# A change to a kernel

A Trainium2 kernel in Tile for eight cores. Each change is traced through the code before it is run; then its result is given, and at the end why.

## The inputs

From the reference program:

~~~python
kernel_name = 'mk_adj_resnorm_d2_adj_r2_2b12ed'
_drawn_inputs = setup_float32
def setup_float32(seed: int=0):
    np.random.seed(seed)
    _w = jnp.asarray
    def _rec_inputs():
        import jax
        import jax.numpy as jnp
        _gk = jax.random.key(0)
        x = -0.000929 + 1 * jax.random.normal(jax.random.fold_in(_gk, 1), (2048, 128), jnp.float32)
        _w = (1.0 + jnp.arange(2048, dtype=jnp.float32)) ** (-0.5)
        _w = _w / _w.mean()
        _pij = jnp.clip(0.000976562 * _w[:, None] * _w[None, :], 0.0, 1.0)
        _a = jax.random.uniform(jax.random.fold_in(_gk, 2), (2048, 2048)) < _pij
        _a = jnp.logical_or(_a, jnp.eye(2048, dtype=bool))
        _af = _a.astype(jnp.float32)
        _af = _af * jax.random.uniform(jax.random.fold_in(_gk, 3), (2048, 2048), jnp.float32, 0.05, 1)
        adj = _af
        return (x, adj)
    x, adj = _rec_inputs()
    def _L0_gnn_setup():
        import jax, jax.numpy as jnp
        import numpy as np
        N = 4096
        D = 128
        key = jax.random.key(0)
        kx, ka, kw1, kw2 = jax.random.split(key, 4)
        x = jax.random.normal(kx, (N, D), dtype=jnp.float32)
        A = jax.random.uniform(ka, (N, N), dtype=jnp.float32)
        s = 0.05
        W1 = jax.random.normal(kw1, (D, D), dtype=jnp.float32) * s
        b1 = jnp.zeros((D,), dtype=jnp.float32)
        W2 = jax.random.normal(kw2, (D, D), dtype=jnp.float32) * s
        b2 = jnp.zeros((D,), dtype=jnp.float32)
        return {'x': x, 'A': A, 'W1': W1, 'b1': b1, 'W2': W2, 'b2': b2}
    _L0_gnn_all = _L0_gnn_setup()
    _L0_gnn_in = {k: v for k, v in _L0_gnn_all.items() if k in ('W1', 'b1', 'W2', 'b2')}
    del _L0_gnn_all
    def _L1_gnn_setup():
        import jax, jax.numpy as jnp
        import numpy as np
        N = 4096
        F_IN = 128
        FILTERS = 128
        EDGE_PROB = 0.004
        key = jax.random.key(0)
        k_x, k_a, k_w1, k_w2, k_w3 = jax.random.split(key, 5)
        x = jax.random.normal(k_x, (N, F_IN), dtype=jnp.float32)
        A = (jax.random.uniform(k_a, (N, N)) < EDGE_PROB).astype(jnp.float32)
        scale = 1.0 / np.sqrt(F_IN)
        W1 = jax.random.normal(k_w1, (F_IN, FILTERS), dtype=jnp.float32) * scale
        W2 = jax.random.normal(k_w2, (F_IN, FILTERS), dtype=jnp.float32) * scale
        W3 = jax.random.normal(k_w3, (F_IN, FILTERS), dtype=jnp.float32) * scale
        return {'x': x, 'A': A, 'W1': W1, 'W2': W2, 'W3': W3}
    _L1_gnn_all = _L1_gnn_setup()
    _L1_gnn_in = {k: v for k, v in _L1_gnn_all.items() if k in ('W1', 'W2', 'W3')}
    del _L1_gnn_all
    return {'x': x, 'adj': adj, 'L0_gnn_W1': _L0_gnn_in['W1'], 'L0_gnn_b1': _L0_gnn_in['b1'], 'L0_gnn_W2': _L0_gnn_in['W2'], 'L0_gnn_b2': _L0_gnn_in['b2'], 'L1_gnn_W1': _L1_gnn_in['W1'], 'L1_gnn_W2': _L1_gnn_in['W2'], 'L1_gnn_W3': _L1_gnn_in['W3']}
def setup_float32(seed=0):
    import zlib
    import numpy as np
    out = dict(_drawn_inputs(seed))
    spreads = {'L0_gnn_b1': (0.0, 0.1), 'L0_gnn_b2': (0.0, 0.1)}
    factors = {}
    for name, (base, spread) in spreads.items():
        noise = np.random.default_rng([zlib.crc32(name.encode()), seed]).standard_normal(out[name].shape)
        drawn = base * np.exp(spread * noise) if base else spread * noise
        out[name] = jnp.asarray(drawn.astype(out[name].dtype))
    for name, factor in factors.items():
        out[name] = (out[name] * factor).astype(out[name].dtype)
    return out
def setup_inputs():
    return {k: jnp.asarray(v).astype(jnp.bfloat16) for k, v in setup_float32(0).items()}
~~~

## The kernel

This version passes the check below.

~~~python
import concourse.bass as bass
from concourse import mybir
from concourse.masks import make_identity
BF = mybir.dt.bfloat16
F32 = mybir.dt.float32
ACT = mybir.ActivationFunctionType
ALU = mybir.AluOpType
ENG = mybir.EngineType
GROUPS = [list(range(8))]
P = 128
F = 128
def input_shard_spec():
    return {}
def kernel(tc, ins, outs):
    nc = tc.nc
    x, adj, out = ins["x"], ins["adj"], outs[0]
    a_src = adj[:, :].rearrange("(t p r) j -> t p r j", t=2, r=8)
    x_src = x[:, :].rearrange("(t p r) f -> t p r f", t=2, r=8)
    o_dst = out[:, :].rearrange("(t p r) f -> t p r f", t=2, r=8)
    with (
        tc.sbuf_pool(name="const", bufs=1) as cp,
        tc.sbuf_pool(name="work", bufs=1) as wp,
        tc.psum_pool(name="ptr", bufs=3) as ptr,
        tc.psum_pool(name="pmm", bufs=1) as pmm,
    ):
        every = {}
        mine = {}
        for n in ("h", "y", "s1", "s2", "o"):
            for t in range(2):
                every[n, t] = wp.tile([P, 8, F], BF, name=f"ev_{n}{t}")
                mine[n, t] = wp.tile([P, F], BF, name=f"mi_{n}{t}")
        with (
            tc.collective(replica_groups=GROUPS, shared_outs=[e[:] for e in every.values()], sems=len(every)) as cc,
            tc.manual_schedule(engines={ENG.PE, ENG.DVE, ENG.Activation, ENG.SP, ENG.Pool}),
        ):
            sem = dict(zip(every, cc.sems))
            junk = cp.tile([P, 512], BF, name="junk")
            nc.vector.memset(junk[:], 0.0)
            ones = cp.tile([1, P], BF, name="ones")
            nc.vector.memset(ones[:], 1.0)
            jps = pmm.tile([P, 512], F32, name="jps")
            def warm(n, cols=128):
                for _ in range(n):
                    nc.tensor.matmul(jps[:, :cols], junk[:, :P], junk[:, :cols], start=True, stop=True)
            xs = [cp.tile([P, 8, F], BF, name=f"xs{c}") for c in range(2)]
            anat = {(t, c): cp.tile([P, 1024], BF, name=f"anat{t}{c}") for t in range(2) for c in range(2)}
            w = {n: cp.tile([F, F], BF, name=n) for n in ins if "_W" in n}
            b = {n: cp.tile([1, F], BF, name=n) for n in ins if "_b" in n}
            xown = cp.tile([P, 2, F], BF, name="xown")
            for c in range(2):
                nc.scalar.dma_start(out=xs[c][:], in_=x_src[c])
            pid = nc.sync.partition_id()
            for t in range(2):
                for c in range(2):
                    nc.sync.dma_start(out=anat[t, c][:], in_=a_src[t, :, bass.ds(pid, 1), c * 1024:(c + 1) * 1024].squeeze(1))
                    if (t, c) == (0, 1):
                        nc.sync.dma_start(out=w["L0_gnn_W1"][:], in_=ins["L0_gnn_W1"][:, :])
                        nc.sync.dma_start(out=b["L0_gnn_b1"][:], in_=ins["L0_gnn_b1"][:].unsqueeze(0))
            nc.sync.dma_start(out=w["L0_gnn_W2"][:], in_=ins["L0_gnn_W2"][:, :])
            nc.sync.dma_start(out=b["L0_gnn_b2"][:], in_=ins["L0_gnn_b2"][:].unsqueeze(0))
            for i in range(1, 4):
                nc.sync.dma_start(out=w[f"L1_gnn_W{i}"][:], in_=ins[f"L1_gnn_W{i}"][:, :])
            for t in range(2):
                nc.sync.dma_start(out=xown[:, t, :], in_=x_src[t, :, bass.ds(pid, 1), :].squeeze(1))
            epst = {}
            for e in (1e-5, 9e-5):
                epst[e] = cp.tile([P, 1], F32, name=f"eps{len(epst)}")
                nc.vector.memset(epst[e][:], e)
            jact = cp.tile([P, 1], F32, name="jact")
            nc.scalar.activation(jact[:], epst[1e-5][:], ACT.Sqrt)
            ident = cp.tile([P, P], BF, name="ident")
            make_identity(nc, ident[:])
            ident3 = cp.tile([P, P], BF, name="ident3")
            nc.vector.tensor_scalar_mul(ident3[:], ident[:], 3.0)
            warm(8, 512)
            at = {(t, c): cp.tile([P, 8, P], BF, name=f"at{t}{c}") for t in range(2) for c in range(2)}
            def transposes(t, c):
                for h in range(2):
                    pt = ptr.tile([P, 4, P], BF, name="pt")
                    for k in range(4):
                        blk = anat[t, c][:].rearrange("p (j r) -> p r j", r=8)[:, h * 4 + k, :]
                        nc.tensor.transpose(pt[:, k, :], blk, ident[:])
                    dst = at[t, c][:, 4 * h:4 * h + 4, :]
                    if h == 0:
                        nc.vector.tensor_copy(dst, pt[:])
                    else:
                        nc.scalar.copy(dst, pt[:])
            acc = {}
            def acc_tiles():
                for t in range(2):
                    acc[t] = pmm.tile([P, P], F32, name=f"acc{t}")
            def part(v, t, c, transposed):
                for r in range(8):
                    a, s = at[t, c][:, r, :], v[:, r, :]
                    nc.tensor.matmul(acc[t][:], s if transposed else a, a if transposed else s, start=c == 0 and r == 0, stop=c == 1 and r == 7)
            def evac(t, dst):
                if t == 0:
                    nc.vector.tensor_copy(dst, acc[t][:])
                else:
                    nc.scalar.copy(dst, acc[t][:])
            def to_sb(t, name):
                s = wp.tile([P, P], BF, name=f"{name}{t}")
                evac(t, s[:])
                return s
            wps = {}
            def bias_mm(t, layer):
                wps[t] = pmm.tile([P, F], F32, name=f"wps{t}")
                nc.tensor.matmul(wps[t][:], ones[:], b[f"L0_gnn_b{layer}"][:], start=True, stop=False)
            def w_mm(t, layer, s):
                nc.tensor.matmul(wps[t][:], s[:], w[f"L0_gnn_W{layer}"][:], start=False, stop=True)
            def send(n, t):
                inc = cc.remote_dma_broadcast_einops(every[n, t][:], mine[n, t][:], remote_sem=sem[n, t], repeat="R p f -> S p R f")
                cc.wait_inc(sem[n, t], inc, acquire=[every[n, t][:]])
            class LN:
                def __init__(self, n, t, src, dst, eps):
                    self.src, self.dst, self.eps = src, dst, eps
                    self.st = wp.tile([P, 6], F32, name=f"st{n}{t}")
                    self.mv = wp.tile([P, 2], F32, name=f"mv{n}{t}")
                    self.rs = wp.tile([P, 1], F32, name=f"rs{n}{t}")
                def stats(self):
                    nc.vector.bn_stats(self.st[:], self.src)
                def aggr(self):
                    nc.vector.bn_aggr(self.mv[:], self.st[:])
                    nc.scalar.activation(self.rs[:], self.mv[:, 1:2], ACT.Sqrt, bias=epst[self.eps][:])
                def recip(self):
                    nc.vector.reciprocal(self.rs[:], self.rs[:])
                def apply(self):
                    nc.vector.tensor_scalar(self.dst, self.src, self.mv[:, 0:1], self.rs[:], op0=ALU.subtract, op1=ALU.mult)
            acc_tiles()
            transposes(0, 0)
            warm(4)
            part(xs[0], 0, 0, True)
            transposes(0, 1)
            bias_mm(0, 1)
            bias_mm(1, 1)
            part(xs[1], 0, 1, True)
            ax0 = to_sb(0, "ax")
            transposes(1, 0)
            w_mm(0, 1, ax0)
            nc.vector.tensor_scalar_max(mine["h", 0][:], wps[0][:], 0.0)
            send("h", 0)
            part(xs[0], 1, 0, True)
            transposes(1, 1)
            warm(4)
            part(xs[1], 1, 1, True)
            ax1 = to_sb(1, "ax")
            warm(3)
            w_mm(1, 1, ax1)
            nc.vector.tensor_scalar_max(mine["h", 1][:], wps[1][:], 0.0)
            send("h", 1)
            warm(20)
            acc_tiles()
            bias_mm(0, 2)
            bias_mm(1, 2)
            part(every["h", 0], 0, 0, True)
            part(every["h", 0], 1, 0, True)
            part(every["h", 1], 0, 1, True)
            ah0 = to_sb(0, "ah")
            part(every["h", 1], 1, 1, True)
            ah1 = to_sb(1, "ah")
            w_mm(0, 2, ah0)
            warm(4)
            w_mm(1, 2, ah1)
            z = {t: wp.tile([P, F], F32, name=f"z{t}") for t in range(2)}
            ln = {t: LN("y", t, z[t][:], mine["y", t][:], 1e-5) for t in range(2)}
            def res(t):
                nc.vector.scalar_tensor_tensor(z[t][:], wps[t][:], 0.0, xown[:, t, :], op0=ALU.max, op1=ALU.add)
            res(0)
            ln[0].stats()
            res(1)
            ln[0].aggr()
            ln[1].stats()
            ln[0].recip()
            ln[1].aggr()
            ln[0].apply()
            send("y", 0)
            ln[1].recip()
            ln[1].apply()
            send("y", 1)
            warm(40)
            def step(src, dst):
                acc_tiles()
                part(every[src, 0], 0, 0, False)
                part(every[src, 0], 1, 0, False)
                part(every[src, 1], 0, 1, False)
                part(every[src, 1], 1, 1, False)
                for t in range(2):
                    evac(t, mine[dst, t][:])
                    send(dst, t)
            def side(n, i):
                pt = ptr.tile([P, 4, P], BF, name="pt")
                s = wp.tile([P, 2, P], BF, name=f"{n}T")
                for t in range(2):
                    nc.tensor.transpose(pt[:, t, :], mine[n, t][:], ident[:])
                nc.scalar.copy(s[:], pt[:, 0:2, :])
                warm(6)
                for t in range(2):
                    nc.tensor.matmul(wps[t][:], s[:, t, :], w[f"L1_gnn_W{i}"][:], start=False, stop=False)
            step("y", "s1")
            for t in range(2):
                wps[t] = pmm.tile([P, F], F32, name=f"wps{t}")
                nc.tensor.matmul(wps[t][:], ident3[:], mine["y", t][:], start=True, stop=False)
            warm(4)
            side("s1", 1)
            step("s1", "s2")
            warm(6)
            side("s2", 2)
            acc_tiles()
            part(every["s2", 0], 0, 0, True)
            part(every["s2", 0], 1, 0, True)
            part(every["s2", 1], 0, 1, True)
            s30 = to_sb(0, "s3")
            part(every["s2", 1], 1, 1, True)
            s31 = to_sb(1, "s3")
            for t, s in ((0, s30), (1, s31)):
                nc.tensor.matmul(wps[t][:], s[:], w["L1_gnn_W3"][:], start=False, stop=True)
            ln = {t: LN("o", t, wps[t][:], mine["o", t][:], 9e-5) for t in range(2)}
            ln[0].stats()
            ln[0].aggr()
            ln[1].stats()
            ln[0].recip()
            ln[1].aggr()
            ln[0].apply()
            send("o", 0)
            ln[1].recip()
            ln[1].apply()
            send("o", 1)
            for t in range(2):
                nc.sync.dma_start(out=o_dst[t], in_=every["o", t][:])
~~~

## The check

Each version is built for the chip and then run in the instruction-level simulator with its race detector on. The run must end, and the outputs must be finite and agree with the reference within bounds. A version can fail by a data race, a semaphore race, a deadlock, NaN or inf, wrong values, a read of memory that it has not written, or a refusal by the build. The simulator fills memory that was never written with NaN and refuses most reads of bytes that still belong to an earlier tile. Tile gives a tile its slot at its first write; tiles of one tag take their slots in the order in which the code first writes them, while other ready work may be reordered; a deadlock over slots is found when the kernel is built. The race detector takes semaphore waits and drains, with what follows from them, as order. Queue order serves between TensorE's matmuls and transposes, except in the row-tile case below; on another engine it does not order a compute instruction's write after an earlier compute instruction's read, whatever the distance. It also counts as data races, when nothing orders them, two engines on one PSUM bank and 32-partition quadrant, reads included; two matmuls from different row tiles of one tiling mode into one bank and quadrant; and two Pool instructions in which different Q7 cores both read or both write the same 16 partitions, the cores being counted from each operand's start partition. A wait on an engine's compute instruction covers its earlier compute instructions. Most reads of SBUF or PSUM bytes last written under another tensor's name are refused, padding included.

## Change 1, to the kernel above

~~~diff
--- before.py
+++ after.py
@@ -9,6 +9,7 @@
 GROUPS = [list(range(8))]
 P = 128
 F = 128
+H = 64
 def input_shard_spec():
     return {}
 def kernel(tc, ins, outs):
@@ -20,15 +21,21 @@
     with (
         tc.sbuf_pool(name="const", bufs=1) as cp,
         tc.sbuf_pool(name="work", bufs=1) as wp,
-        tc.psum_pool(name="ptr", bufs=3) as ptr,
+        tc.psum_pool(name="ptr", bufs=2) as ptr,
         tc.psum_pool(name="pmm", bufs=1) as pmm,
     ):
         every = {}
         mine = {}
-        for n in ("h", "y", "s1", "s2", "o"):
-            for t in range(2):
+        for t in range(2):
+            for n in ("h", "o"):
                 every[n, t] = wp.tile([P, 8, F], BF, name=f"ev_{n}{t}")
                 mine[n, t] = wp.tile([P, F], BF, name=f"mi_{n}{t}")
+            for n in ("u", "t", "v"):
+                for h in range(2):
+                    every[n, t, h] = wp.tile([P, 8, H], BF, name=f"ev_{n}{t}{h}")
+                    if n == "u":
+                        continue
+                    mine[n, t, h] = wp.tile([P, H], BF, name=f"mi_{n}{t}{h}")
         with (
             tc.collective(replica_groups=GROUPS, shared_outs=[e[:] for e in every.values()], sems=len(every)) as cc,
             tc.manual_schedule(engines={ENG.PE, ENG.DVE, ENG.Activation, ENG.SP, ENG.Pool}),
@@ -38,10 +45,14 @@
             nc.vector.memset(junk[:], 0.0)
             ones = cp.tile([1, P], BF, name="ones")
             nc.vector.memset(ones[:], 1.0)
-            jps = pmm.tile([P, 512], F32, name="jps")
-            def warm(n, cols=128):
+            bank_no = [0]
+            def bank(i, name, cols=F):
+                bank_no[0] += 1
+                return pmm.tile([P, cols], F32, name=f"{name}_{bank_no[0]}", tag=f"bank{i}")
+            def warm(n, cols=128, i=5):
+                jps = bank(i, "jps", cols)
                 for _ in range(n):
-                    nc.tensor.matmul(jps[:, :cols], junk[:, :P], junk[:, :cols], start=True, stop=True)
+                    nc.tensor.matmul(jps[:], junk[:, :P], junk[:, :cols], start=True, stop=True)
             xs = [cp.tile([P, 8, F], BF, name=f"xs{c}") for c in range(2)]
             anat = {(t, c): cp.tile([P, 1024], BF, name=f"anat{t}{c}") for t in range(2) for c in range(2)}
             w = {n: cp.tile([F, F], BF, name=n) for n in ins if "_W" in n}
@@ -53,11 +64,11 @@
             for t in range(2):
                 for c in range(2):
                     nc.sync.dma_start(out=anat[t, c][:], in_=a_src[t, :, bass.ds(pid, 1), c * 1024:(c + 1) * 1024].squeeze(1))
-                    if (t, c) == (0, 1):
-                        nc.sync.dma_start(out=w["L0_gnn_W1"][:], in_=ins["L0_gnn_W1"][:, :])
-                        nc.sync.dma_start(out=b["L0_gnn_b1"][:], in_=ins["L0_gnn_b1"][:].unsqueeze(0))
-            nc.sync.dma_start(out=w["L0_gnn_W2"][:], in_=ins["L0_gnn_W2"][:, :])
-            nc.sync.dma_start(out=b["L0_gnn_b2"][:], in_=ins["L0_gnn_b2"][:].unsqueeze(0))
+            for i in range(1, 3):
+                nc.sync.dma_start(out=w[f"L0_gnn_W{i}"][:], in_=ins[f"L0_gnn_W{i}"][:, :])
+                nc.sync.dma_start(out=b[f"L0_gnn_b{i}"][:], in_=ins[f"L0_gnn_b{i}"][:].unsqueeze(0))
+            b2col = cp.tile([P, 1], BF, name="b2col")
+            nc.sync.dma_start(out=b2col[:], in_=ins["L0_gnn_b2"][:].unsqueeze(1))
             for i in range(1, 4):
                 nc.sync.dma_start(out=w[f"L1_gnn_W{i}"][:], in_=ins[f"L1_gnn_W{i}"][:, :])
             for t in range(2):
@@ -86,34 +97,29 @@
                     else:
                         nc.scalar.copy(dst, pt[:])
             acc = {}
-            def acc_tiles():
-                for t in range(2):
-                    acc[t] = pmm.tile([P, P], F32, name=f"acc{t}")
-            def part(v, t, c, transposed):
+            wps = {}
+            def part(v, t, c):
                 for r in range(8):
-                    a, s = at[t, c][:, r, :], v[:, r, :]
-                    nc.tensor.matmul(acc[t][:], s if transposed else a, a if transposed else s, start=c == 0 and r == 0, stop=c == 1 and r == 7)
-            def evac(t, dst):
-                if t == 0:
-                    nc.vector.tensor_copy(dst, acc[t][:])
-                else:
-                    nc.scalar.copy(dst, acc[t][:])
+                    nc.tensor.matmul(acc[t][:], v[:, r, :], at[t, c][:, r, :], start=c == 0 and r == 0, stop=c == 1 and r == 7)
             def to_sb(t, name):
                 s = wp.tile([P, P], BF, name=f"{name}{t}")
-                evac(t, s[:])
+                if t == 0:
+                    nc.vector.tensor_copy(s[:], acc[t][:])
+                else:
+                    nc.scalar.copy(s[:], acc[t][:])
                 return s
-            wps = {}
             def bias_mm(t, layer):
-                wps[t] = pmm.tile([P, F], F32, name=f"wps{t}")
+                wps[t] = bank(2 + t, "wps")
                 nc.tensor.matmul(wps[t][:], ones[:], b[f"L0_gnn_b{layer}"][:], start=True, stop=False)
             def w_mm(t, layer, s):
                 nc.tensor.matmul(wps[t][:], s[:], w[f"L0_gnn_W{layer}"][:], start=False, stop=True)
-            def send(n, t):
-                inc = cc.remote_dma_broadcast_einops(every[n, t][:], mine[n, t][:], remote_sem=sem[n, t], repeat="R p f -> S p R f")
-                cc.wait_inc(sem[n, t], inc, acquire=[every[n, t][:]])
+            def send(*key, src=None):
+                src = mine[key][:] if src is None else src
+                inc = cc.remote_dma_broadcast_einops(every[key][:], src, remote_sem=sem[key], repeat="R p f -> S p R f")
+                cc.wait_inc(sem[key], inc, acquire=[every[key][:]])
             class LN:
-                def __init__(self, n, t, src, dst, eps):
-                    self.src, self.dst, self.eps = src, dst, eps
+                def __init__(self, n, t, src, eps):
+                    self.src, self.eps = src, eps
                     self.st = wp.tile([P, 6], F32, name=f"st{n}{t}")
                     self.mv = wp.tile([P, 2], F32, name=f"mv{n}{t}")
                     self.rs = wp.tile([P, 1], F32, name=f"rs{n}{t}")
@@ -124,47 +130,75 @@
                     nc.scalar.activation(self.rs[:], self.mv[:, 1:2], ACT.Sqrt, bias=epst[self.eps][:])
                 def recip(self):
                     nc.vector.reciprocal(self.rs[:], self.rs[:])
-                def apply(self):
-                    nc.vector.tensor_scalar(self.dst, self.src, self.mv[:, 0:1], self.rs[:], op0=ALU.subtract, op1=ALU.mult)
-            acc_tiles()
+                def apply(self, dst):
+                    nc.vector.tensor_scalar(dst, self.src, self.mv[:, 0:1], self.rs[:], op0=ALU.subtract, op1=ALU.mult)
+            for t in range(2):
+                acc[t] = bank(t, "acc")
             transposes(0, 0)
-            warm(4)
-            part(xs[0], 0, 0, True)
             transposes(0, 1)
+            part(xs[0], 0, 0)
+            transposes(1, 0)
+            part(xs[1], 0, 1)
+            ax0 = to_sb(0, "ax")
+            transposes(1, 1)
+            part(xs[0], 1, 0)
             bias_mm(0, 1)
             bias_mm(1, 1)
-            part(xs[1], 0, 1, True)
-            ax0 = to_sb(0, "ax")
-            transposes(1, 0)
             w_mm(0, 1, ax0)
             nc.vector.tensor_scalar_max(mine["h", 0][:], wps[0][:], 0.0)
             send("h", 0)
-            part(xs[0], 1, 0, True)
-            transposes(1, 1)
-            warm(4)
-            part(xs[1], 1, 1, True)
+            part(xs[1], 1, 1)
             ax1 = to_sb(1, "ax")
             warm(3)
             w_mm(1, 1, ax1)
             nc.vector.tensor_scalar_max(mine["h", 1][:], wps[1][:], 0.0)
             send("h", 1)
-            warm(20)
-            acc_tiles()
+            cmat = cp.tile([P, P], BF, name="cmat")
+            nc.vector.tensor_scalar_add(cmat[:], ident[:], -1.0 / F)
+            w3p = bank(4, "w3p")
+            nc.tensor.matmul(w3p[:], cmat[:], w["L1_gnn_W3"][:], start=True, stop=True)
+            w3c = cp.tile([P, F], BF, name="w3c")
+            nc.scalar.copy(w3c[:], w3p[:])
+            b2f = cp.tile([P, 1], F32, name="b2f")
+            nc.scalar.copy(b2f[:], b2col[:])
+            def flip(src, name):
+                pt = ptr.tile([P, 4, P], BF, name="pt")
+                s = wp.tile([P, 2, P], BF, name=name)
+                for t in range(2):
+                    nc.tensor.transpose(pt[:, t, :], src(t), ident[:])
+                nc.scalar.copy(s[:], pt[:, 0:2, :])
+                return s
+            xT = flip(lambda t: xown[:, t, :], "xT")
+            for t in range(2):
+                acc[t] = bank(t, "acc")
+            part(every["h", 0], 0, 0)
+            part(every["h", 0], 1, 0)
             bias_mm(0, 2)
             bias_mm(1, 2)
-            part(every["h", 0], 0, 0, True)
-            part(every["h", 0], 1, 0, True)
-            part(every["h", 1], 0, 1, True)
+            part(every["h", 1], 0, 1)
             ah0 = to_sb(0, "ah")
-            part(every["h", 1], 1, 1, True)
+            part(every["h", 1], 1, 1)
             ah1 = to_sb(1, "ah")
-            w_mm(0, 2, ah0)
-            warm(4)
-            w_mm(1, 2, ah1)
             z = {t: wp.tile([P, F], F32, name=f"z{t}") for t in range(2)}
-            ln = {t: LN("y", t, z[t][:], mine["y", t][:], 1e-5) for t in range(2)}
+            y = {t: wp.tile([P, F], BF, name=f"y{t}") for t in range(2)}
+            rT = {t: wp.tile([P, P], BF, name=f"rT{t}") for t in range(2)}
+            wt = {t: bank(t, "wt") for t in range(2)}
+            up = {}
+            for t, ah in ((0, ah0), (1, ah1)):
+                w_mm(t, 2, ah)
+                nc.tensor.matmul(wt[t][:], w["L0_gnn_W2"][:], ah[:], start=True, stop=True)
+            ln = {t: LN("y", t, z[t][:], 1e-5) for t in range(2)}
             def res(t):
                 nc.vector.scalar_tensor_tensor(z[t][:], wps[t][:], 0.0, xown[:, t, :], op0=ALU.max, op1=ALU.add)
+                nc.scalar.activation(rT[t][:], wt[t][:], ACT.Relu, bias=b2f[:])
+                up[t] = bank(4 + t, "up")
+                nc.tensor.matmul(up[t][:], xT[:, t, :], w3c[:], start=True, stop=False)
+                nc.tensor.matmul(up[t][:], rT[t][:], w3c[:], start=False, stop=True)
+            mu = {t: wp.tile([P, F], BF, name=f"mu{t}") for t in range(2)}
+            def u_out(t):
+                nc.vector.tensor_scalar_mul(mu[t][:], up[t][:], ln[t].rs[:])
+                for h in range(2):
+                    send("u", t, h, src=mu[t][:, h * H:(h + 1) * H])
             res(0)
             ln[0].stats()
             res(1)
@@ -172,58 +206,47 @@
             ln[1].stats()
             ln[0].recip()
             ln[1].aggr()
-            ln[0].apply()
-            send("y", 0)
+            u_out(0)
             ln[1].recip()
-            ln[1].apply()
-            send("y", 1)
-            warm(40)
-            def step(src, dst):
-                acc_tiles()
-                part(every[src, 0], 0, 0, False)
-                part(every[src, 0], 1, 0, False)
-                part(every[src, 1], 0, 1, False)
-                part(every[src, 1], 1, 1, False)
-                for t in range(2):
-                    evac(t, mine[dst, t][:])
-                    send(dst, t)
-            def side(n, i):
-                pt = ptr.tile([P, 4, P], BF, name="pt")
-                s = wp.tile([P, 2, P], BF, name=f"{n}T")
-                for t in range(2):
-                    nc.tensor.transpose(pt[:, t, :], mine[n, t][:], ident[:])
-                nc.scalar.copy(s[:], pt[:, 0:2, :])
-                warm(6)
-                for t in range(2):
-                    nc.tensor.matmul(wps[t][:], s[:, t, :], w[f"L1_gnn_W{i}"][:], start=False, stop=False)
-            step("y", "s1")
-            for t in range(2):
-                wps[t] = pmm.tile([P, F], F32, name=f"wps{t}")
-                nc.tensor.matmul(wps[t][:], ident3[:], mine["y", t][:], start=True, stop=False)
-            warm(4)
-            side("s1", 1)
-            step("s1", "s2")
-            warm(6)
-            side("s2", 2)
-            acc_tiles()
-            part(every["s2", 0], 0, 0, True)
-            part(every["s2", 0], 1, 0, True)
-            part(every["s2", 1], 0, 1, True)
-            s30 = to_sb(0, "s3")
-            part(every["s2", 1], 1, 1, True)
-            s31 = to_sb(1, "s3")
-            for t, s in ((0, s30), (1, s31)):
-                nc.tensor.matmul(wps[t][:], s[:], w["L1_gnn_W3"][:], start=False, stop=True)
-            ln = {t: LN("o", t, wps[t][:], mine["o", t][:], 9e-5) for t in range(2)}
+            u_out(1)
+            for t in range(2):
+                ln[t].apply(y[t][:])
+            warm(20, i=2)
+            yT = flip(lambda t: y[t][:], "yT")
+            def rows(out_ap, src, t, c, h, stop):
+                for r in range(8):
+                    nc.tensor.matmul(out_ap, at[t, c][:, r, :], every[src, c, h][:, r, :], start=False, stop=stop and r == 7)
+            def step(src, dst, wn):
+                for h in range(2):
+                    ps = {t: bank(2 * h + t, "st", H) for t in range(2)}
+                    for t in range(2):
+                        nc.tensor.matmul(ps[t][:], yT[:, t, :], w[wn][:, h * H:(h + 1) * H], start=True, stop=False)
+                    for c in range(2):
+                        for t in range(2):
+                            rows(ps[t][:], src, t, c, h, c == 1)
+                    nc.vector.tensor_copy(mine[dst, 0, h][:], ps[0][:])
+                    send(dst, 0, h)
+                    nc.scalar.copy(mine[dst, 1, h][:], ps[1][:])
+                    send(dst, 1, h)
+            step("u", "t", "L1_gnn_W2")
+            step("t", "v", "L1_gnn_W1")
+            zp = {t: bank(4 + t, "zp") for t in range(2)}
+            for t in range(2):
+                nc.tensor.matmul(zp[t][:], ident3[:], y[t][:], start=True, stop=False)
+            for h in range(2):
+                for c in range(2):
+                    for t in range(2):
+                        rows(zp[t][:, h * H:(h + 1) * H], "v", t, c, h, c == 1 and h == 1)
+            ln = {t: LN("o", t, zp[t][:], 9e-5) for t in range(2)}
             ln[0].stats()
             ln[0].aggr()
             ln[1].stats()
             ln[0].recip()
             ln[1].aggr()
-            ln[0].apply()
+            ln[0].apply(mine["o", 0][:])
             send("o", 0)
             ln[1].recip()
-            ln[1].apply()
+            ln[1].apply(mine["o", 1][:])
             send("o", 1)
             for t in range(2):
                 nc.sync.dma_start(out=o_dst[t], in_=every["o", t][:])
~~~

### Trace

**Step 1: the diff in order.**
- `H = 64` is added. Pool `ptr` goes from `bufs=3` to `bufs=2`.
- `every`/`mine`: y, s1 and s2 go. u, t and v arrive in halves of `[P, 8, H]`. `mine` has no u entry. Semaphores go from 10 to 2·2 + 3·2·2 = 16.
- `bank(i, …)` gives every `pmm` tile a tag `bank0`..`bank5`. `warm` makes a new `jps` per call, by default in bank5.
- Weight loads are reordered, and `b2col` is a new `[P, 1]` load.
- `part` loses `transposed`, `send` takes `*key` and `src`, and `LN.apply` takes `dst`.
- First phase: transposes and bias matmuls are reordered.
- New: `cmat`, `w3c`, `b2f`, `flip`, `xT`, `wt`, `rT`, `up`, `mu`, `yT`.
- `step` and the final sum are rewritten over halves. `zp` sits in banks 4 and 5.

**Step 2: PSUM space.** Six tags with `bufs=1` make six banks. `pt` is `[P, 4, P]` bf16, 1 KiB, padded to a bank, twice. The largest tagged tile is `jps` with 512 fp32 columns, 2 KiB. 6 + 2 = 8 banks, exactly what a partition has.

**Step 3: slot chains, looking for a cycle.** Each tag's tiles in code order:
- bank0: acc, acc, wt0, st(t,h0), st(v,h0); bank1 likewise with t=1.
- bank2: wps(layer 1), wps(layer 2), jps from `warm(20, i=2)`, st(t,h1), st(v,h1). bank3 is the same without the jps.
- bank4: w3p, up0, zp0.
- bank5: jps(512), jps from `warm(3)`, up1, zp1.

Does any first write need a reader that stands later on a queue? The second acc0 needs `ax0`'s copy, issued far earlier. wt0 needs `ah0`'s copy, issued before. The bank2 jps needs `res(0)`'s `scalar_tensor_tensor`, earlier on VectorE. up0 needs `nc.scalar.copy(w3c[:], w3p[:])`, earlier. zp needs the two `u_out` reads, earlier. st(v,h0) needs the copies of st(t,h0), earlier. Every release precedes its claimant in program order, so no cycle forms.

`pt` with two slots: each tile is copied out right after its four transposes, alternately by VectorE and ScalarE. Tile n needs a slot freed by an earlier tile's copy, already issued.

**Step 4: queue cycles around `res`.** `res(0)` puts on TensorE `up[0]`'s two matmuls, the second needing `rT[0]` from ScalarE, which needs `wt[0]`. Both wt matmuls stand earlier on TensorE. ScalarE's next work is `rT[1]`, then the Sqrt of `ln[0]`, which needs `bn_aggr`. VectorE's order is z0, stats, z1, aggr, stats, recip, aggr, `u_out(0)`; the last needs `up[0]` only. No loop appears.

**Step 5: the algebra.** The old code formed 3y + (Ay)W1 + (A²y)W2 + (A³y)W3. New: t = A·u + yW2, v = A·t + yW1, z = A·v + 3y. With u = yW3 this expands to the same sum. The calls are `step("u", "t", "L1_gnn_W2")`, then `step("t", "v", "L1_gnn_W1")`: the right weights at the right depth.

Is u equal to yW3? `cmat` is identity minus 1/128 everywhere, symmetric. Its entries −1/128 and 127/128 are exact in bf16. `w3c` = cmat·W3, so z·w3c = (z − mean)W3. `up` sums xT·w3c and rT·w3c, and `u_out` scales by `ln[t].rs`. Is `rs` already inverted then? For t=0, `ln[0].recip()` precedes `u_out(0)`; for t=1, `ln[1].recip()` precedes `u_out(1)`. Yes, on both.

**Step 6: orientation.** `part` now always has `v` stationary: acc is [f, p], as `transposed=True` was. `wt` has W2 stationary and `ah` moving, giving [f', p] = (ah·W2) transposed; `b2f` is per partition, hence per f'. So `rT` is relu transposed. As a stationary operand it contracts over f' against `w3c`'s rows: [p, f]. `xT` likewise. In `rows`, `at` is stationary [j, p] and `every[src, c, h][:, r, :]` moves 64 columns: [p, 64]. All agree.

**Step 7: accumulation flags.** In `step`, h=0, t=0: the yT matmul has `start=True` on its own bank, then 16 `start=False` matmuls on the same 64 columns, the last at c=1, r=7 stopping. t=1 interleaves in another bank. h=1 uses banks 2 and 3.

For `zp`, `ident3` starts all 128 columns, setting every bit; the halves then add to columns 0–63 and 64–127. No second start clears them. The first half never receives `stop=True`: does that hurt the read? The Trainium skill's PSUM page states that the last-matmul flag behaves as an ordinary accumulate, and that hardware allows a synchronised read of a partial sum. The values are complete by then, after h=1's final matmul on the in-order TensorE.

**Step 8: bank conflicts.** ScalarE reads wt0 in bank0 while TensorE may write bank1. VectorE reads wps in banks 2 and 3 and up in banks 4 and 5. In `step`, copies read banks 0 and 1 while h=1 fills 2 and 3. Same-tile accesses by two engines carry tracked dependencies. `bias_mm` with K=1 and `w_mm` with K=128 share a bank. The full-array matmul is not a different row tile of the same tiling mode, so queue order serves.

**Step 9: sends.** `send("u", t, h, src=mu[t][:, h*H:(h+1)*H])` passes `[P, 64]` against `every` `[P, 8, 64]`, matching the einops pattern. `mine[key]` is evaluated only when `src is None`, so the missing u entry is not touched. Each key owns one semaphore and is broadcast once: t and v four times each, u four, h and o two each, 16 in all. Every receive buffer is written once, so no peer overwrites data still being read. TensorE consumes (0,h), then (1,h); all waits stand after their own sends on every core.

**Step 10: new operands and first writers.** `b2col` loads `[128, 1]` from a contiguous vector through `unsqueeze(1)`: 2-byte runs, slow but legal, on partitions through dim 0. `b2f` is its fp32 copy. `tensor_scalar_mul` takes one PSUM tensor and an SBUF pointer scalar. The Relu reads PSUM. `y` is written by `apply` before `flip` and `ident3` read it. `pt[:, 0:2, :]` is fully written before its copy. `jps` is never read. GpSimd touches no PSUM.

**Step 11: precision.** `w3c`, `rT` and u are each rounded to bf16, and t and v replace rounded s1 and s2. Relu gives z a mean comparable to its spread, so cancellation through `w3c` costs well under a percent.

**Step 12: forecast.** No fault was found. What remains is rounding and a builder check on the narrow `b2col` load. The riskiest new access is `rows` accumulating into halves of `zp`, opened by `nc.tensor.matmul(zp[t][:], ident3[:], y[t][:], start=True, stop=False)`, which sets all columns first. A pass is expected.

Verdict before the run: it passes the check (chance of passing: 82 in 100).

### Result

The version passed the check.

## Why change 1 passed

A near version deadlocked:

~~~text
concourse.bass_interp.DeadlockException: Deadlock detected!
Tile up_13_390 (needed by I-391, InstMatmult from kernel.py::193) is waiting for a slot of tag 'bank5' of pool 'pmm' (bufs=1); all of that tag's slots are held by jps_147.
If the tiles on a line above must be live at the same time, raise bufs= for their tag or give some of them another tag.
Core 0, ins I-392, InstMatmult from kernel.py::194 deadlocked waiting for instruction I-391, InstMatmult from kernel.py::193 to start in instruction I-392
Core 0, ins I-405, InstTensorScalarPtr from kernel.py::197 deadlocked waiting for instruction I-392, InstMatmult from kernel.py::194 to complete in instruction I-405
[cut]
~~~

From that version to this one:

~~~diff
--- before.py
+++ after.py
@@ -34,4 +34,6 @@
                 for h in range(2):
                     every[n, t, h] = wp.tile([P, 8, H], BF, name=f"ev_{n}{t}{h}")
+                    if n == "u":
+                        continue
                     mine[n, t, h] = wp.tile([P, H], BF, name=f"mi_{n}{t}{h}")
         with (
@@ -44,8 +46,12 @@
             ones = cp.tile([1, P], BF, name="ones")
             nc.vector.memset(ones[:], 1.0)
-            jps = pmm.tile([P, 512], F32, name="jps", tag="bank5")
-            def warm(n, cols=128):
+            bank_no = [0]
+            def bank(i, name, cols=F):
+                bank_no[0] += 1
+                return pmm.tile([P, cols], F32, name=f"{name}_{bank_no[0]}", tag=f"bank{i}")
+            def warm(n, cols=128, i=5):
+                jps = bank(i, "jps", cols)
                 for _ in range(n):
-                    nc.tensor.matmul(jps[:, :cols], junk[:, :P], junk[:, :cols], start=True, stop=True)
+                    nc.tensor.matmul(jps[:], junk[:, :P], junk[:, :cols], start=True, stop=True)
             xs = [cp.tile([P, 8, F], BF, name=f"xs{c}") for c in range(2)]
             anat = {(t, c): cp.tile([P, 1024], BF, name=f"anat{t}{c}") for t in range(2) for c in range(2)}
@@ -91,8 +97,4 @@
                     else:
                         nc.scalar.copy(dst, pt[:])
-            bank_no = [0]
-            def bank(i, name, cols=F):
-                bank_no[0] += 1
-                return pmm.tile([P, cols], F32, name=f"{name}_{bank_no[0]}", tag=f"bank{i}")
             acc = {}
             wps = {}
@@ -210,5 +212,5 @@
             for t in range(2):
                 ln[t].apply(y[t][:])
-            warm(20)
+            warm(20, i=2)
             yT = flip(lambda t: y[t][:], "yT")
             def rows(out_ap, src, t, c, h, stop):
@@ -235,5 +237,5 @@
                 for c in range(2):
                     for t in range(2):
-                        rows(zp[t][:, h * H:(h + 1) * H], "v", t, c, h, c == 1)
+                        rows(zp[t][:, h * H:(h + 1) * H], "v", t, c, h, c == 1 and h == 1)
             ln = {t: LN("o", t, zp[t][:], 9e-5) for t in range(2)}
             ln[0].stats()
~~~

The tightest place is tag `bank5`, where `jps` and `up[1]` share the only slot. A tile gives up its slot after its last accessor. In the near version one `jps` tile, tagged `bank5`, served every `warm` call, and `warm(20)` stands after `u_out(1)` in the code. So `jps` still had a TensorE access to come when `up[1]` first asked for the slot, and that access is behind `up[1]`'s matmuls on the same hand-ordered queue. The message shows it: `up_13_390`, needed by I-391, waits for `bank5`, "held by jps_147". I-392 waits for I-391, and I-405, an InstTensorScalarPtr (likely the multiply in `u_out`), waits for I-392.

In the passing version `jps = bank(i, "jps", cols)` stands inside `warm`, so each call has its own tile. The last `jps` before `up[1]` in `bank5` is that of `warm(3)`, whose matmuls are all earlier on TensorE. `warm(20, i=2)` claims `bank2`, free once `res(0)` has read `wps[0]`, also earlier. The per-call tile breaks the cycle; whether `i=2` alone matters was not run. In the kernel before the change `jps` was untagged with a bank to itself, so nothing waited on it. The deciding rule, release after all accessors, is Tile's; the message confirms the held slot.

On a chip. No chip run of this version is shown, and a pass in the simulator leaves that open.

The trace in hindsight. The forecast was right. Step 3 decided it: its `bank5` list has `jps` once per call ahead of `up1`, though the link from `warm(3)`'s `jps` to `up1` was never tested by name.

Step 3 is false in "right after its four transposes, alternately by VectorE and ScalarE": `flip` makes two transposes per `pt` and copies only on ScalarE, for two of the ten `pt` tiles. Step 4 is false in "the last needs `up[0]` only": the multiply also reads `ln[t].rs[:]`, already inverted.

Step 11's "well under a percent" was a guess; the result settles only that the values stayed in bounds. It also settles that the build accepted the narrow `b2col` load.

To carry over. When a scratch PSUM tile is put under a tag shared with working tiles, find its last access in queue order: if, on a hand-ordered queue, that access stands behind the first write of the next tile of the same single slot, the build deadlocks; a fresh tile per use avoided it here.
